# Rebalanced ternary-weight preparation between two engines, and a separately scheduled final tile with extra PSUM banks

A Trainium2 kernel in raw Bass, reviewed for correctness before it was run.

## The reference

~~~python
import numpy as np
import jax
import jax.numpy as jnp
def _softmax(x, axis=-1):
    return jax.nn.softmax(x, axis=axis)
def _gelu(x):
    return jax.nn.gelu(x, approximate=True)
def _silu(x):
    return jax.nn.silu(x)
def _sigmoid(x):
    return jax.nn.sigmoid(x)
def _layernorm(x, axis=-1, eps=1e-05):
    m = jnp.mean(x, axis=axis, keepdims=True)
    v = jnp.var(x, axis=axis, keepdims=True)
    return (x - m) / jnp.sqrt(v + eps)
def _scatter_add(tgt, idx, src, axis=0):
    return tgt.at[idx].add(src)
def _segment_sum(src, seg, n):
    return jax.ops.segment_sum(src, seg, n)
kernel_name = 'mk_adaln_ffn_d2_seqx_r4_a31564'
def setup_inputs(seed: int=0):
    np.random.seed(seed)
    _w = jnp.asarray
    def _rec_inputs():
        import jax
        import jax.numpy as jnp
        _rk = jax.random.key(seed)
        x = -7.109e-05 + 0.9999 * jax.random.normal(jax.random.fold_in(_rk, 1), (32, 64, 1024), jnp.float32)
        _lenS = 64 - jax.random.randint(jax.random.fold_in(_rk, 7), (32,), 0, max(1, 64 // 4) + 1, jnp.int32)
        _lenS2 = 64 - jax.random.randint(jax.random.fold_in(_rk, 8), (32,), 0, max(1, 64 // 4) + 1, jnp.int32)
        itok_B_0_15 = jax.random.randint(jax.random.fold_in(_rk, 11), (32,), 0, 16, jnp.int32)
        return (x, itok_B_0_15)
    x, itok_B_0_15 = _rec_inputs()
    def _L0_cond_setup():
        import jax, jax.numpy as jnp
        import numpy as np
        B, C, T = (64, 64, 1024)
        S, D = (16, 64)
        key = jax.random.key(seed)
        k1, k2, k3 = jax.random.split(key, 3)
        x = jax.random.normal(k1, (B, C, T), dtype=jnp.float32)
        condition = jax.random.randint(k2, (B,), 0, S, dtype=jnp.int64)
        bound = float(np.sqrt(6.0 / C))
        weights = jax.random.uniform(k3, (S, C, D), dtype=jnp.float32, minval=-bound, maxval=bound)
        return {'x': x, 'condition': condition, 'weights': weights}
    _L0_cond_all = _L0_cond_setup()
    _L0_cond_in = {k: v for k, v in _L0_cond_all.items() if k in ('weights',)}
    del _L0_cond_all
    def _L0_ffn_setup():
        import jax, jax.numpy as jnp
        import numpy as np
        THRESHOLD = 0.05
        def ternary_project(w, threshold=THRESHOLD, use_ste=True):
            reduce_axes = tuple(range(w.ndim - 1))
            scale = jnp.mean(jnp.abs(w), axis=reduce_axes, keepdims=True)
            ternary = jnp.where(jnp.abs(w) < threshold, 0.0, jnp.sign(w)) * scale
            if use_ste:
                return w + jax.lax.stop_gradient(ternary - w)
            return ternary
        key = jax.random.key(seed)
        kx, kw = jax.random.split(key)
        B, S, D, O = (8, 512, 1024, 1024)
        x = jax.random.normal(kx, (B, S, D), dtype=jnp.float32)
        w = jax.random.normal(kw, (D, O), dtype=jnp.float32) * 0.02
        b = jnp.zeros((O,), dtype=jnp.float32)
        return {'x': x, 'w': w, 'b': b}
    _L0_ffn_all = _L0_ffn_setup()
    _L0_ffn_in = {k: v for k, v in _L0_ffn_all.items() if k in ('w', 'b')}
    del _L0_ffn_all
    def _L1_cond_setup():
        import jax, jax.numpy as jnp
        import numpy as np
        NUM_CONDITIONS = 16
        IN_CH = 64
        OUT_CH = 64
        B = 64
        T = 1024
        key = jax.random.key(seed)
        k_x, k_w, k_c = jax.random.split(key, 3)
        x = jax.random.normal(k_x, (B, IN_CH, T), dtype=jnp.float32)
        bound = float(np.sqrt(6.0 / IN_CH))
        weights = jax.random.uniform(k_w, (NUM_CONDITIONS, IN_CH, OUT_CH), dtype=jnp.float32, minval=-bound, maxval=bound)
        condition = jax.random.randint(k_c, (B,), 0, NUM_CONDITIONS, dtype=jnp.int64)
        return {'x': x, 'weights': weights, 'condition': condition}
    _L1_cond_all = _L1_cond_setup()
    _L1_cond_in = {k: v for k, v in _L1_cond_all.items() if k in ('weights',)}
    del _L1_cond_all
    def _L1_ffn_setup():
        import jax, jax.numpy as jnp
        import numpy as np
        NF4_LEVELS = jnp.array([-1.0, -0.6961928009986877, -0.5250730514526367, -0.39491748809814453, -0.28444138169288635, -0.18477343022823334, -0.09105003625154495, 0.0, 0.07958029955625534, 0.16093020141124725, 0.24611230194568634, 0.33791524171829224, 0.44070982933044434, 0.5626170039176941, 0.7229568362236023, 1.0], dtype=jnp.float32)
        GROUP_SIZE = 64
        SCALING = 32.0 / 8.0
        key = jax.random.key(seed)
        k0, k1, k2, k3, k4, k5 = jax.random.split(key, 6)
        B, S, IN, OUT, R = (4, 512, 1024, 1024, 8)
        x = jax.random.normal(k0, (B, S, IN), dtype=jnp.float32)
        q_weight = jax.random.randint(k1, (OUT, IN), 0, 16, dtype=jnp.int32)
        q_scale = jax.random.uniform(k2, (OUT * IN // GROUP_SIZE,), dtype=jnp.float32, minval=0.005, maxval=0.05)
        bias = jax.random.normal(k3, (OUT,), dtype=jnp.float32) * 0.01
        lora_A = jax.random.normal(k4, (R, IN), dtype=jnp.float32) * 0.01
        lora_B = jax.random.normal(k5, (OUT, R), dtype=jnp.float32) * 0.01
        return {'x': x, 'q_weight': q_weight, 'q_scale': q_scale, 'bias': bias, 'lora_A': lora_A, 'lora_B': lora_B}
    _L1_ffn_all = _L1_ffn_setup()
    _L1_ffn_in = {k: v for k, v in _L1_ffn_all.items() if k in ('q_weight', 'q_scale', 'bias', 'lora_A', 'lora_B')}
    del _L1_ffn_all
    return {'x': x, 'itok_B_0_15': itok_B_0_15, 'L0_cond_weights': _L0_cond_in['weights'], 'L0_ffn_w': _L0_ffn_in['w'], 'L0_ffn_b': _L0_ffn_in['b'], 'L1_cond_weights': _L1_cond_in['weights'], 'L1_ffn_q_weight': _L1_ffn_in['q_weight'], 'L1_ffn_q_scale': _L1_ffn_in['q_scale'], 'L1_ffn_bias': _L1_ffn_in['bias'], 'L1_ffn_lora_A': _L1_ffn_in['lora_A'], 'L1_ffn_lora_B': _L1_ffn_in['lora_B']}
def reference(x, itok_B_0_15, L0_cond_weights, L0_ffn_w, L0_ffn_b, L1_cond_weights, L1_ffn_q_weight, L1_ffn_q_scale, L1_ffn_bias, L1_ffn_lora_A, L1_ffn_lora_B):
    import jax
    import jax.numpy as jnp
    def _L0_cond_ref(x, condition, weights):
        import jax, jax.numpy as jnp
        import numpy as np
        B, C, T = (64, 64, 1024)
        S, D = (16, 64)
        W = weights[condition]
        return jnp.einsum('bct,bcd->bdt', x, W)
    def _L0_ffn_ref(x, w, b):
        import jax, jax.numpy as jnp
        import numpy as np
        THRESHOLD = 0.05
        def ternary_project(w, threshold=THRESHOLD, use_ste=True):
            reduce_axes = tuple(range(w.ndim - 1))
            scale = jnp.mean(jnp.abs(w), axis=reduce_axes, keepdims=True)
            ternary = jnp.where(jnp.abs(w) < threshold, 0.0, jnp.sign(w)) * scale
            if use_ste:
                return w + jax.lax.stop_gradient(ternary - w)
            return ternary
        y = x @ ternary_project(w, threshold=THRESHOLD, use_ste=True)
        return y + b
    def _L1_cond_ref(x, weights, condition):
        import jax, jax.numpy as jnp
        import numpy as np
        NUM_CONDITIONS = 16
        IN_CH = 64
        OUT_CH = 64
        B = 64
        T = 1024
        W = weights[condition]
        return jnp.einsum('bct,bcd->bdt', x, W)
    def _L1_ffn_ref(x, q_weight, q_scale, bias, lora_A, lora_B):
        import jax, jax.numpy as jnp
        import numpy as np
        NF4_LEVELS = jnp.array([-1.0, -0.6961928009986877, -0.5250730514526367, -0.39491748809814453, -0.28444138169288635, -0.18477343022823334, -0.09105003625154495, 0.0, 0.07958029955625534, 0.16093020141124725, 0.24611230194568634, 0.33791524171829224, 0.44070982933044434, 0.5626170039176941, 0.7229568362236023, 1.0], dtype=jnp.float32)
        GROUP_SIZE = 64
        SCALING = 32.0 / 8.0
        OUT, IN = q_weight.shape
        w = NF4_LEVELS[q_weight].reshape(-1, GROUP_SIZE) * q_scale[:, None]
        w = w.reshape(OUT, IN).astype(x.dtype)
        base = jnp.einsum('bsi,oi->bso', x, w) + bias
        lora = jnp.einsum('bsr,or->bso', jnp.einsum('bsi,ri->bsr', x, lora_A), lora_B)
        return base + SCALING * lora
    x = x + _L0_ffn_ref(_L0_cond_ref(x, itok_B_0_15, L0_cond_weights), L0_ffn_w, L0_ffn_b)
    x = x + _L1_ffn_ref(_L1_cond_ref(x, L1_cond_weights, itok_B_0_15), L1_ffn_q_weight, L1_ffn_q_scale, L1_ffn_bias, L1_ffn_lora_A, L1_ffn_lora_B)
    return x
_drawn_inputs = setup_inputs
def setup_inputs(seed=0):
    import zlib
    import numpy as np
    out = dict(_drawn_inputs(seed))
    spreads = {'L0_ffn_b': (0.0, 0.1)}
    factors = {'L1_ffn_bias': 7.427}
    for name, (base, spread) in spreads.items():
        noise = np.random.default_rng([zlib.crc32(name.encode()), seed]).standard_normal(out[name].shape)
        drawn = base * np.exp(spread * noise) if base else spread * noise
        out[name] = jnp.asarray(drawn.astype(out[name].dtype))
    for name, factor in factors.items():
        out[name] = (out[name] * factor).astype(out[name].dtype)
    return out
~~~

## The kernel before

This version passed the check below.

~~~python
from contextlib import ExitStack
import numpy as np
import concourse.bass as bass
from concourse import mybir
F32 = mybir.dt.float32
F32R = mybir.dt.float32r
I32 = mybir.dt.int32
I8 = mybir.dt.int8
ALU = mybir.AluOpType
ACT = mybir.ActivationFunctionType
P = 128
BANK = 512
THRESHOLD = 0.05
LORA_SCALING = 32.0 / 8.0
NF4_LEVELS = [-1.0, -0.6961928009986877, -0.5250730514526367, -0.39491748809814453,
              -0.28444138169288635, -0.18477343022823334, -0.09105003625154495, 0.0,
              0.07958029955625534, 0.16093020141124725, 0.24611230194568634, 0.33791524171829224,
              0.44070982933044434, 0.5626170039176941, 0.7229568362236023, 1.0]
NF4_ZERO = 7
def line_through(a, level_a, b, level_b):
    f = np.float32
    want = (f(level_a), f(level_b))
    def near(v):
        up = down = f(v)
        yield up
        for _ in range(200):
            up, down = np.nextafter(up, f(9)), np.nextafter(down, f(-9))
            yield up
            yield down
    for slope in near((float(level_b) - float(level_a)) / (b - a)):
        for offset in near(float(level_a) - a * float(slope)):
            if all(f(q * float(slope) + float(offset)) == w for q, w in zip((a, b), want)):
                return float(slope), float(offset)
    raise ValueError("no such line")
def nf4_lines():
    lv = [np.float32(x) for x in NF4_LEVELS]
    z = NF4_ZERO
    above = [line_through(k, lv[z + k], k + 1, lv[z + k + 1]) for k in (1, 3, 5, 7)]
    below = [line_through(-k, -lv[z - k], -k - 1, -lv[z - k - 1]) for k in (1, 3, 5)]
    below.append((-0.5, 1.0 - 0.5 * z))
    for q in range(16):
        d = q - z
        up = max(0.0, *(np.float32(d * s + o) for s, o in above))
        down = max(0.0, *(np.float32(d * s + o) for s, o in below))
        assert np.float32(up) - np.float32(down) == lv[q]
    return above, below
def build(nc, x, itok, mix0, w0, b0, mix1, q_weight, q_scale, b1, lora_a, lora_b, out):
    B, C, T = x.shape
    NCOND = mix0.shape[0]
    G = q_scale.shape[0] * 64 // T // T * (T // 64)
    R = lora_a.shape[0]
    NT = B * C // P
    KB = T // P
    NH = T // BANK
    HB = KB // NH
    ND = KB * NH
    GH = G // NH
    NL = 4
    NC = NL - 1
    LR = 2
    assert C * 2 == P and NH == 2 and ND == NT and G == 16 and R == 8
    above, below = nf4_lines()
    x_v = x.rearrange("(t s) c f -> t (s c) f", s=2)
    out_v = out.rearrange("(t s) c f -> t (s c) f", s=2)
    w0_v = w0.rearrange("(k p) o -> k p o", p=P)
    q_v = q_weight.rearrange("(o p) (h i) -> o h p i", p=P, h=NH)
    scale_v = q_scale.rearrange("(o p g) -> p o g", p=P, g=G)
    lora_b_v = lora_b.rearrange("(o p) r -> p o r", p=P)
    with ExitStack() as ctx:
        def sb(name, shape, dt):
            return ctx.enter_context(nc.sbuf_tensor(name, shape, dt))
        def ps(name, shape):
            return ctx.enter_context(nc.psum_tensor(name, shape, F32))
        def sem(name):
            return ctx.enter_context(nc.semaphore(name))
        X = sb("X", [P, NT, T], F32)
        xin = sb("xin", [P, 2, T], F32)
        T0 = sb("T0", [P, KB, T], F32R)
        Wh = sb("Wh", [P, KB, T], F32R)
        Wl = sb("Wl", [P, KB, T], F32R)
        hh = sb("hh", [P, 2, KB, P], F32R)
        hl = sb("hl", [P, 2, KB, P], F32R)
        ys = sb("ys", [P, BANK], F32)
        yh = sb("yh", [P, NH, BANK], F32R)
        yl = sb("yl", [P, NH, BANK], F32R)
        col_scale = sb("col_scale", [P, T], F32)
        bias = sb("bias", [P, T], F32)
        mix_raw = sb("mix_raw", [P, P], F32)
        mix_h = sb("mix_h", [P, 2, P], F32R)
        mix_l = sb("mix_l", [P, 2, P], F32R)
        loraA = sb("loraA", [P, T], F32R)
        loraB = sb("loraB", [P, T], F32R)
        scales = sb("scales", [P, KB, G], F32)
        ident = sb("ident", [P, P], F32)
        q_raw = sb("q_raw", [P, BANK], I32)
        q_mid = sb("q_mid", [P, 2, BANK], I8)
        side_p = sb("side_p", [P, 2, BANK], F32)
        side_n = sb("side_n", [P, BANK], F32)
        tok = sb("tok", [1, B], I32)
        def w_raw(k):
            return X[:, NT - KB + k, :]
        ones = X[:, 7, 0:P]
        a_raw = X[:, 6, :]
        b_wide = X[:, 5, :].rearrange("p (o r) -> p o r", o=KB)
        b_raw = X[:, 4, 0:KB * R].rearrange("p (o r) -> p o r", o=KB)
        xT = [ps(f"xT{h}", [P, HB, P]) for h in range(NH)]
        acc = [ps(f"acc{n}", [P, BANK]) for n in range(NH)]
        z = ps("z", [P, BANK])
        wT = ps("wT", [P, HB, P])
        line = [ps(f"line{j}", [P, BANK]) for j in range(LR)]
        wT_flat = wT[:, :, :].rearrange("p b c -> p (b c)")
        xT_flat = xT[1][:, :, :].rearrange("p b c -> p (b c)")
        col_sum = [wT_flat, xT_flat]
        s_tok = sem("s_tok")
        s_xin = [sem(f"s_xin{k}") for k in range(2)]
        s_win = [sem(f"s_win{k}") for k in range(KB)]
        s_mixin = sem("s_mixin")
        s_b0 = sem("s_b0")
        s_b1 = sem("s_b1")
        s_scales = sem("s_scales")
        s_ain = sem("s_ain")
        s_bin = sem("s_bin")
        s_qin = sem("s_qin")
        s_out = sem("s_out")
        s_zero = sem("s_zero")
        s_ident = sem("s_ident")
        s_fill = sem("s_fill")
        s_settled = sem("s_settled")
        s_xb = sem("s_xb")
        s_xT = sem("s_xT")
        s_hh = sem("s_hh")
        s_hl = sem("s_hl")
        s_acc = sem("s_acc")
        s_ys = sem("s_ys")
        s_yh = sem("s_yh")
        s_ylt0 = sem("s_ylt0")
        s_yl0 = sem("s_yl0")
        s_yl1 = sem("s_yl1")
        s_mixh = sem("s_mixh")
        s_mixl = sem("s_mixl")
        s_z = sem("s_z")
        s_zs = sem("s_zs")
        s_res = sem("s_res")
        s_neg = sem("s_neg")
        s_T0 = sem("s_T0")
        s_sign = sem("s_sign")
        s_abs = sem("s_abs")
        s_abs2 = sem("s_abs2")
        s_sum = sem("s_sum")
        s_colsum = sem("s_colsum")
        s_colscale = sem("s_colscale")
        s_ah = sem("s_ah")
        s_al = sem("s_al")
        s_b4 = sem("s_b4")
        s_bT = sem("s_bT")
        s_loraB = sem("s_loraB")
        s_qmid = sem("s_qmid")
        s_line = sem("s_line")
        s_max = sem("s_max")
        s_lev = sem("s_lev")
        s_wn = sem("s_wn")
        s_wT = sem("s_wT")
        s_Wh = sem("s_Wh")
        s_Wl = sem("s_Wl")
        LAST = 2 * NT - 1
        sign_chunks = [2, 4, 6]
        abs_order = [0, 2, 1, 4, 3, 6, 5, 7]
        def need(eng, s, v):
            if not isinstance(v, int) or v > 0:
                eng.wait_ge(s, v)
        def tile_of(g, layer):
            return X[:, bass.ds(g - layer * NT, 1), :].rearrange("p a f -> p (a f)")
        def half_of(g, layer, n):
            return tile_of(g, layer)[:, n * BANK:(n + 1) * BANK]
        def exists(g):
            return not isinstance(g, int) or 0 <= g <= LAST
        def layer_of(g, layer):
            return g // NT if isinstance(g, int) else layer
        def has_piece(d, layer):
            return 0 <= d < ND if isinstance(d, int) else layer == 0
        def steps(eng, one, loop, start=None):
            for layer in range(2):
                first = layer * NT
                if start and layer == 0:
                    start()
                else:
                    one(first, 0, layer)
                    one(first + 1, 1, layer)
                with eng.Fori(first // 2 + 1, (first + NT) // 2 - 1) as i:
                    loop["i"] = i
                    for parity in range(2):
                        one(2 * i + parity, parity, layer)
                one(first + NT - 2, 0, layer)
                one(first + NT - 1, 1, layer)
        def half_index(g, off, parity, loop):
            if isinstance(g, int):
                return (g + off) // 2
            return loop["i"] + (parity + off) // 2
        block = ctx.enter_context(nc.Block())
        @block.sync
        def _(sp):
            loop = {}
            def load_x(g, parity, layer):
                need(sp, s_xT, NH * (g - 1))
                need(sp, s_xb, g - 1)
                if layer == 0:
                    src = x_v[bass.ds(g, 1)].rearrange("a p f -> p (a f)")
                else:
                    sp.wait_ge(s_res, NH * (g - NT + 1))
                    src = tile_of(g, layer)
                sp.dma_start(xin[:, parity, :], src).then_inc(s_xin[parity], 16)
            def load_mix(g, layer):
                need(sp, s_mixl, g)
                table = mix1 if layer else mix0
                for s in range(2):
                    c = sp.value_load(tok[0:1, bass.ds(2 * (g - layer * NT) + s, 1)],
                                      min_val=0, max_val=NCOND - 1)
                    sp.dma_start(mix_raw[s * C:(s + 1) * C, s * C:(s + 1) * C],
                                 table[bass.ds(c, 1)].rearrange("a c d -> c (a d)")
                                 ).then_inc(s_mixin, 16)
            def load_q(d, o, parity):
                need(sp, s_qmid, d)
                sp.dma_start(q_raw[:, :], q_v[bass.ds(o, 1), parity].rearrange("a p i -> p (a i)")
                             ).then_inc(s_qin, 16)
            def store(g):
                sp.wait_ge(s_res, NH * (g + 1))
                sp.dma_start(out_v[bass.ds(g - NT, 1)].rearrange("a p f -> p (a f)"),
                             tile_of(g, 1)).then_inc(s_out, 16)
            load_x(0, 0, 0)
            for k in range(KB):
                sp.dma_start(w_raw(k), w0_v[k]).then_inc(s_win[k], 16)
                if k == 1:
                    sp.dma_start(tok[:, :], itok.rearrange("(a b) -> a b", a=1)).then_inc(s_tok, 16)
            load_x(1, 1, 0)
            load_q(0, 0, 0)
            sp.wait_ge(s_tok, 16)
            sp.wait_ge(s_fill, 4)
            load_mix(0, 0)
            for r in range(4):
                sp.dma_start(a_raw[32 * r:32 * r + R, :], lora_a).then_inc(s_ain, 16)
            sp.dma_start(scales[:, :, :], scale_v).then_inc(s_scales, 16)
            def one(g, parity, layer):
                if exists(g + 2):
                    load_x(g + 2, parity, layer_of(g + 2, layer))
                if layer == 0 and isinstance(g, int) and g == NT - 2:
                    sp.wait_ge(s_xb, NT)
                    sp.dma_start(bias[:, :], b1.rearrange("(a f) -> a f", a=1).to_broadcast([P, T])
                                 ).then_inc(s_b1, 16)
                if exists(g + 1):
                    load_mix(g + 1, layer_of(g + 1, layer))
                if layer == 0 and not (isinstance(g, int) and g + 1 >= ND):
                    load_q(g + 1, half_index(g, 1, parity, loop), 1 - parity)
                if layer == 1 and not (isinstance(g, int) and g - 2 < NT):
                    store(g - 2)
            steps(sp, one, loop)
            store(LAST - 1)
            store(LAST)
            sp.wait_ge(s_out, 16 * NT)
        @block.gpsimd
        def _(pool):
            loop = {}
            def settle():
                pool.sem_inc(s_settled, 1)
            def add_bias(g, parity, layer):
                pool.wait_ge(s_xin[parity], 16 * ((g // 2 if isinstance(g, int) else loop["gi"])
                                                  + 1))
                if isinstance(g, int) and g == 0:
                    pool.wait_ge(s_b0, 16)
                if isinstance(g, int) and g == NT:
                    pool.wait_ge(s_b1, 16)
                settle()
                pool.tensor_tensor(tile_of(g, layer), xin[:, parity, :], bias[:, :], ALU.add
                                   ).then_inc(s_xb, 1)
            def low_y(g, n):
                pool.wait_ge(s_yh, NH * g + n + 1)
                settle()
                pool.tensor_tensor(yl[:, n, :], ys[:, :], yh[:, n, :].bitcast(F32), ALU.subtract
                                   ).then_inc(s_yl0, 1)
            def weight(d, parity, o):
                lev = side_p[:, parity, :]
                pool.wait_ge(s_max, 2 * NC * (d + 1))
                settle()
                pool.tensor_tensor(lev, lev, side_n[:, :], ALU.subtract).then_inc(s_lev, 1)
                pool.wait_ge(s_lev, d + 1)
                settle()
                sc = scales[:, bass.ds(o, 1), parity * GH:(parity + 1) * GH].rearrange(
                    "p a g -> p (a g)").unsqueeze(2).to_broadcast([P, GH, BANK // GH])
                lev3 = lev.rearrange("p (g i) -> p g i", g=GH)
                pool.tensor_tensor(lev3, lev3, sc, ALU.mult).then_inc(s_wn, 1)
            pool.memset(ident[:, :], 0.0).then_inc(s_zero, 1)
            pool.wait_ge(s_zero, 1)
            pool.affine_select(out=ident[:, :], in_=ident[:, :], compare_op=ALU.not_equal, fill=1.0,
                               base=0, pattern=[[-1, P]], channel_multiplier=1).then_inc(s_ident, 1)
            add_bias(0, 0, 0)
            for j in range(1, KB - 1):
                pool.wait_ge(s_abs, j + 1)
                if j == KB - 2:
                    pool.wait_ge(s_abs2, 1)
                if j == 1:
                    pool.tensor_tensor(col_scale[:, :], w_raw(abs_order[0]), w_raw(abs_order[1]),
                                       ALU.add).then_inc(s_sum, 1)
                else:
                    pool.wait_ge(s_sum, j - 1)
                    pool.tensor_tensor(col_scale[:, :], col_scale[:, :], w_raw(abs_order[j]),
                                       ALU.add).then_inc(s_sum, 1)
            pool.wait_ge(s_scales, 16)
            def one(g, parity, layer):
                if exists(g + 1):
                    loop["gi"] = half_index(g, 1, parity, loop)
                    add_bias(g + 1, 1 - parity, layer_of(g + 1, layer))
                if isinstance(g, int) and g == 0:
                    pool.wait_ge(s_xb, 2)
                    pool.wait_ge(s_ah, 1)
                    pool.tensor_tensor(loraA[64:P, :], a_raw[64:P, :], loraA[64:P, :].bitcast(F32),
                                       ALU.subtract).then_inc(s_al, 1)
                    pool.wait_ge(s_al, 1)
                if layer == 0:
                    if not (isinstance(g, int) and g == 0):
                        low_y(g, 0)
                    weight(g, parity, half_index(g, 0, parity, loop))
                    if not (isinstance(g, int) and g == 0):
                        low_y(g, 1)
            steps(pool, one, loop)
        @block.scalar
        def _(act):
            loop = {}
            def high_x(g, parity):
                for h in range(NH):
                    act.wait_ge(s_xT, NH * g + h + 1)
                    if h == 0:
                        need(act, s_acc, NH * (g - 1))
                    act.activation(hh[:, parity, h * HB:(h + 1) * HB, :], xT[h][:, :, :], ACT.Copy
                                   ).then_inc(s_hh, 1)
            def high_mix(g, parity):
                act.wait_ge(s_mixin, 32 * (g + 1))
                need(act, s_z, NH * (g - 1))
                act.activation(mix_h[:, parity, :], mix_raw[:, :], ACT.Copy).then_inc(s_mixh, 1)
            def high_y(g, n, layer):
                m = NH * g + n
                need(act, s_z, m - 1)
                if layer == 0 and not (isinstance(g, int) and g == 0):
                    act.wait_ge(s_ys, m - NH + 1)
                    src = ys[:, :]
                else:
                    act.wait_ge(s_acc, m + 1)
                    src = acc[n][:, :]
                act.activation(yh[:, n, :], src, ACT.Copy).then_inc(s_yh, 1)
            def lines(d, parity, start, stop):
                if start == 0:
                    act.wait_ge(s_qin, 16 * (d + 1))
                    need(act, s_line, 2 * NL * (d - 1))
                    act.activation(q_mid[:, parity, :], q_raw[:, :], ACT.Copy,
                                   bias=-float(NF4_ZERO)).then_inc(s_qmid, 1)
                    act.wait_ge(s_qmid, d + 1)
                for number in range(start, stop):
                    side, j = divmod(number, NL)
                    slope, offset = (above, below)[side][j]
                    if j == 0 and side == 0:
                        need(act, s_wT, d - 1)
                        dst = side_p[:, parity, :]
                    elif j == 0:
                        need(act, s_lev, d)
                        dst = side_n[:, :]
                    else:
                        c = NC * side + j - 1
                        need(act, s_max, 2 * NC * d + c - LR + 1)
                        if isinstance(d, int) and d == 0:
                            act.wait_ge(s_loraB, NH)
                        dst = line[c % LR][:, :]
                    act.activation(dst, q_mid[:, parity, :], ACT.Copy, scale=slope, bias=offset
                                   ).then_inc(s_line, 1)
            def high_w(d, parity, o):
                act.wait_ge(s_wT, d + 1)
                act.activation(Wh[:, parity * HB:(parity + 1) * HB, bass.ds(o * P, P)], wT[:, :, :],
                               ACT.Copy).then_inc(s_Wh, 1)
            act.dma_start(b_raw, lora_b_v).then_inc(s_bin, 16)
            act.dma_start(bias[:, :], b0.rearrange("(a f) -> a f", a=1).to_broadcast([P, T])
                          ).then_inc(s_b0, 16)
            high_x(0, 0)
            for k in abs_order:
                if k in sign_chunks:
                    act.wait_ge(s_win[k], 16)
                    act.activation(T0[:, k, :], w_raw(k), ACT.Sign).then_inc(s_sign, 1)
                    act.wait_ge(s_sign, sign_chunks.index(k) + 1)
                else:
                    act.wait_ge(s_T0, k + 1)
                if k == abs_order[-1]:
                    high_x(1, 1)
                act.activation(w_raw(k), w_raw(k), ACT.Abs).then_inc(s_abs, 1)
            def start():
                for n in range(NH):
                    high_y(0, n, 0)
                high_x(2, 0)
                high_mix(0, 0)
                for h in range(NH):
                    act.wait_ge(s_bT, h + 1)
                    act.activation(loraB[:, h * BANK:(h + 1) * BANK], line[h][:, :], ACT.Copy
                                   ).then_inc(s_loraB, 1)
                lines(0, 0, 0, 3)
                act.wait_ge(s_ain, 64)
                act.activation(loraA[:, :], a_raw, ACT.Copy).then_inc(s_ah, 1)
                lines(0, 0, 3, 6)
                for n in range(NH):
                    act.wait_ge(s_colsum, n + 1)
                    act.activation(col_scale[:, n * BANK:(n + 1) * BANK], col_sum[n], ACT.Copy,
                                   scale=1.0 / T).then_inc(s_colscale, 1)
                lines(0, 0, 6, 8)
                high_mix(1, 1)
                lines(1, 1, 0, 1)
                high_y(1, 0, 0)
                lines(1, 1, 1, 6)
                high_w(0, 0, 0)
                lines(1, 1, 6, 8)
                high_y(1, 1, 0)
            def one(g, parity, layer):
                if exists(g + 1):
                    high_x(g + 1, 1 - parity)
                high_mix(g, parity)
                if layer == 0:
                    lines(g, parity, 0, 4)
                high_y(g, 0, layer)
                if layer == 0:
                    lines(g, parity, 4, 6)
                if has_piece(g - 1, layer):
                    high_w(g - 1, 1 - parity, half_index(g, -1, parity, loop))
                if layer == 0:
                    lines(g, parity, 6, 8)
                high_y(g, 1, layer)
            steps(act, one, loop, start)
        @block.vector
        def _(dve):
            loop = {}
            def low_mix(g, parity):
                dve.wait_ge(s_mixh, g + 1)
                dve.tensor_tensor(mix_l[:, parity, :], mix_raw[:, :],
                                  mix_h[:, parity, :].bitcast(F32), ALU.subtract
                                  ).then_inc(s_mixl, 1)
            def low_x(g, parity):
                for h in range(NH):
                    dve.wait_ge(s_hh, NH * g + h + 1)
                    blocks = slice(h * HB, (h + 1) * HB)
                    dve.tensor_tensor(hl[:, parity, blocks, :], xT[h][:, :, :],
                                      hh[:, parity, blocks, :].bitcast(F32), ALU.subtract
                                      ).then_inc(s_hl, 1)
            def leave_y(g, n, layer):
                m = NH * g + n
                if isinstance(g, int) and g == 0:
                    dve.wait_ge(s_yh, n + 1)
                    dve.tensor_tensor(yl[:, n, :], acc[n][:, :], yh[:, n, :].bitcast(F32),
                                      ALU.subtract).then_inc(s_ylt0, 1)
                elif layer == 0:
                    dve.wait_ge(s_acc, m + 1)
                    need(dve, s_yl0, m - NH)
                    if isinstance(g, int) and g == 1:
                        dve.wait_ge(s_colscale, n + 1)
                    dve.tensor_tensor(ys[:, :], acc[n][:, :],
                                      col_scale[:, n * BANK:(n + 1) * BANK], ALU.mult
                                      ).then_inc(s_ys, 1)
                else:
                    dve.wait_ge(s_yh, m + 1)
                    dve.tensor_tensor(yl[:, n, :], acc[n][:, :], yh[:, n, :].bitcast(F32),
                                      ALU.subtract).then_inc(s_yl1, 1)
            def result(g, n, layer):
                dve.wait_ge(s_z, NH * g + n + 1)
                dve.wait_ge(s_xb, g + 1)
                t = half_of(g, layer, n)
                dve.tensor_tensor(t, t, z[:, :], ALU.add).then_inc(s_res, 1)
            def scale_z(n):
                dve.wait_ge(s_z, n + 1)
                dve.wait_ge(s_colscale, n + 1)
                dve.tensor_tensor(z[:, :], z[:, :], col_scale[:, n * BANK:(n + 1) * BANK],
                                  ALU.mult).then_inc(s_zs, 1)
                dve.wait_ge(s_zs, n + 1)
            def maxima(d, parity, start, stop):
                for c in range(start, stop):
                    side, j = divmod(c, NC)
                    dst = side_n[:, :] if side else side_p[:, parity, :]
                    dve.wait_ge(s_line, 2 * NL * d + NL * side + j + 2)
                    if j == 0:
                        ins = dve.scalar_tensor_tensor(dst, dst, 0.0, line[c % LR][:, :],
                                                       ALU.max, ALU.max)
                    else:
                        dve.wait_ge(s_max, 2 * NC * d + c)
                        ins = dve.tensor_tensor(dst, dst, line[c % LR][:, :], ALU.max)
                    ins.then_inc(s_max, 1)
            def low_w(d, parity, o):
                dve.wait_ge(s_Wh, d + 1)
                part = (slice(None), slice(parity * HB, (parity + 1) * HB), bass.ds(o * P, P))
                dve.tensor_tensor(Wl[part], wT[:, :, :], Wh[part].bitcast(F32), ALU.subtract
                                  ).then_inc(s_Wl, 1)
            for where, value in ((X[:, 5, :], 0.0), (mix_raw[:, :], 0.0), (ones, 1.0),
                                 (a_raw, 0.0)):
                dve.memset(where, value).then_inc(s_fill, 1)
            dve.wait_ge(s_bin, 16)
            dve.wait_ge(s_fill, 1)
            dve.tensor_scalar(b_raw, b_raw, LORA_SCALING, None, ALU.mult).then_inc(s_b4, 1)
            dve.wait_ge(s_b4, 1)
            for c in (0, 64):
                dve.tensor_copy(b_wide[:, :, c:c + R].bitcast(F32R), b_raw).then_inc(s_b4, 1)
            dve.wait_ge(s_b4, 3)
            for c in (32, 96):
                dve.tensor_tensor(b_wide[:, :, c:c + R], b_raw, b_wide[:, :, 0:R],
                                  ALU.subtract).then_inc(s_b4, 1)
            for k in range(KB):
                if k in sign_chunks:
                    dve.wait_ge(s_abs, abs_order.index(k) + 1)
                    dve.scalar_tensor_tensor(T0[:, k, :], w_raw(k), THRESHOLD,
                                             T0[:, k, :].bitcast(F32), ALU.is_ge, ALU.mult
                                             ).then_inc(s_T0, 1)
                else:
                    dve.wait_ge(s_win[k], 16)
                    dve.tensor_scalar(T0[:, k, :], w_raw(k), -THRESHOLD, None, ALU.is_le
                                      ).then_inc(s_neg, 1)
                    dve.wait_ge(s_neg, k + 1 - sum(c < k for c in sign_chunks))
                    dve.scalar_tensor_tensor(T0[:, k, :], w_raw(k), THRESHOLD,
                                             T0[:, k, :].bitcast(F32), ALU.is_ge, ALU.subtract
                                             ).then_inc(s_T0, 1)
                if k == 0:
                    low_x(0, 0)
            low_x(1, 1)
            def start():
                for n in range(NH):
                    leave_y(0, n, 0)
                dve.wait_ge(s_abs, KB)
                dve.tensor_tensor(w_raw(abs_order[-2]), w_raw(abs_order[-2]),
                                  w_raw(abs_order[-1]), ALU.add).then_inc(s_abs2, 1)
                low_x(2, 0)
                low_mix(0, 0)
                maxima(0, 0, 0, 4)
                leave_y(1, 0, 0)
                maxima(0, 0, 4, 6)
                scale_z(0)
                result(0, 0, 0)
                low_mix(1, 1)
                maxima(1, 1, 0, 4)
                low_w(0, 0, 0)
                maxima(1, 1, 4, 6)
                leave_y(1, 1, 0)
                scale_z(1)
            def one(g, parity, layer):
                if exists(g - 2):
                    result(g - 2, 1, layer_of(g - 2, layer))
                if exists(g + 1):
                    low_x(g + 1, 1 - parity)
                low_mix(g, parity)
                if layer == 0:
                    maxima(g, parity, 0, 1)
                leave_y(g, 0, layer)
                if layer == 0:
                    maxima(g, parity, 1, 2)
                if exists(g - 1):
                    result(g - 1, 0, layer_of(g - 1, layer))
                if layer == 0:
                    maxima(g, parity, 2, 4)
                if has_piece(g - 1, layer):
                    low_w(g - 1, 1 - parity, half_index(g, -1, parity, loop))
                if layer == 0:
                    maxima(g, parity, 4, 6)
                leave_y(g, 1, layer)
            steps(dve, one, loop, start)
            result(LAST - 1, 1, 1)
            result(LAST, 0, 1)
            result(LAST, 1, 1)
        @block.tensor
        def _(pe):
            loop = {}
            def turn_x(g, parity):
                pe.wait_ge(s_xin[parity], 16 * ((g // 2 if isinstance(g, int) else loop["gi"]) + 1))
                need(pe, s_hl, NH * g)
                for k in range(KB):
                    mm = pe.transpose(xT[k // HB][:, k % HB, :], xin[:, parity, k * P:(k + 1) * P],
                                      ident[:, :])
                    if k % HB == HB - 1:
                        mm.then_inc(s_xT, 1)
            def main(g, n, parity, layer):
                cols = slice(n * BANK, (n + 1) * BANK)
                before = layer_of(g - 1, layer)
                if isinstance(g, int) and g == 1:
                    pe.wait_ge(s_ylt0, n + 1)
                elif before == 0:
                    pe.wait_ge(s_ys, NH * (g - 2) + n + 1)
                else:
                    pe.wait_ge(s_yl1, NH * (g - 1 - NT) + n + 1)
                if n == 0:
                    pe.wait_ge(s_hl, NH * (g + 1))
                if layer == 0:
                    terms = [(hh, T0), (hl, T0)]
                else:
                    terms = [(hh, Wh), (hl, Wh), (hh, Wl)]
                for k in range(KB):
                    if isinstance(g, int) and g == NT and k % HB == 0:
                        pe.wait_ge(s_Wl, ND // NH * (n + 1) - 1 + k // HB)
                    for j, (a, b) in enumerate(terms):
                        mm = pe.matmul(acc[n][:, :], a[:, parity, k, :], b[:, k, cols],
                                       start=(k == 0 and j == 0),
                                       stop=(k == KB - 1 and j == len(terms) - 1))
                mm.then_inc(s_acc, 1)
            def main_first():
                pe.wait_ge(s_hl, NH)
                for k in range(KB):
                    if k == KB - 3:
                        turn_x(1, 1)
                    pe.wait_ge(s_T0, k + 1)
                    for n in range(NH):
                        for a in (hh, hl):
                            mm = pe.matmul(acc[n][:, :], a[:, 0, k, :],
                                           T0[:, k, n * BANK:(n + 1) * BANK],
                                           start=(k == 0 and a is hh),
                                           stop=(k == KB - 1 and a is hl))
                        if k == KB - 1:
                            mm.then_inc(s_acc, 1)
            def mix(g, n, parity, layer):
                m = NH * g + n
                need(pe, s_res, m)
                if isinstance(g, int) and g == 0:
                    pe.wait_ge(s_ylt0, n + 1)
                elif layer == 0:
                    pe.wait_ge(s_yl0, m - NH + 1)
                else:
                    pe.wait_ge(s_yl1, m - NH * NT + 1)
                if n == 0:
                    pe.wait_ge(s_mixl, g + 1)
                pe.matmul(z[:, :], mix_h[:, parity, :], yh[:, n, :], start=True, stop=False)
                pe.matmul(z[:, :], mix_h[:, parity, :], yl[:, n, :], start=False, stop=False)
                pe.matmul(z[:, :], mix_l[:, parity, :], yh[:, n, :], start=False, stop=True
                          ).then_inc(s_z, 1)
            def turn_w(d, parity, o):
                pe.wait_ge(s_wn, d + 1)
                need(pe, s_Wl, d)
                for j in range(HB):
                    k = parity * HB + j
                    pe.matmul(wT[:, j, :], side_p[:, parity, j * P:(j + 1) * P], ident[:, :],
                              is_transpose=True, start=True, stop=False)
                    mm = pe.matmul(wT[:, j, :], loraA[:, k * P:(k + 1) * P],
                                   loraB[:, bass.ds(o * P, P)], start=False, stop=True)
                mm.then_inc(s_wT, 1)
            pe.wait_ge(s_ident, 1)
            turn_x(0, 0)
            pe.wait_ge(s_b4, 5)
            for o in range(KB):
                mm = pe.transpose(line[o // HB][:, o % HB * P:(o % HB + 1) * P], b_wide[:, o, :],
                                  ident[:, :])
                if o % HB == HB - 1:
                    mm.then_inc(s_bT, 1)
            def start():
                main_first()
                turn_x(2, 0)
                main(1, 0, 1, 0)
                pe.wait_ge(s_sum, KB - 2)
                pe.wait_ge(s_fill, 3)
                pe.wait_ge(s_hl, NH * 3)
                for n in range(NH):
                    pe.matmul(col_sum[n], ones, col_scale[:, n * BANK:(n + 1) * BANK],
                              start=True, stop=True).then_inc(s_colsum, 1)
                mix(0, 0, 0, 0)
                main(1, 1, 1, 0)
                mix(0, 1, 0, 0)
                pe.wait_ge(s_colscale, NH)
                pe.wait_ge(s_loraB, NH)
                pe.wait_ge(s_al, 1)
                turn_w(0, 0, 0)
            def one(g, parity, layer):
                if exists(g + 1):
                    loop["gi"] = half_index(g, 1, parity, loop)
                    turn_x(g + 1, 1 - parity)
                main(g, 0, parity, layer)
                if exists(g - 1):
                    mix(g - 1, 0, 1 - parity, layer_of(g - 1, layer))
                if has_piece(g - 1, layer):
                    turn_w(g - 1, 1 - parity, half_index(g, -1, parity, loop))
                main(g, 1, parity, layer)
                if exists(g - 1):
                    mix(g - 1, 1, 1 - parity, layer_of(g - 1, layer))
            steps(pe, one, loop, start)
            mix(LAST, 0, LAST % 2, 1)
            mix(LAST, 1, LAST % 2, 1)
def kernel(**inputs):
    import numpy as _np
    import concourse.bacc as _bacc
    from concourse import mybir as _mybir
    from concourse.bass_utils import run_bass_kernel_spmd as _run
    names = ["x", "itok_B_0_15", "L0_cond_weights", "L0_ffn_w", "L0_ffn_b", "L1_cond_weights",
             "L1_ffn_q_weight", "L1_ffn_q_scale", "L1_ffn_bias", "L1_ffn_lora_A", "L1_ffn_lora_B"]
    nc = _bacc.Bacc("TRN2", target_bir_lowering=False, num_devices=1, dynamic_dma_scratch_size=1024)
    arrays, args = {}, []
    for name in names:
        a = _np.ascontiguousarray(inputs[name])
        arrays[f"in_{name}"] = a
        args.append(nc.dram_tensor(f"in_{name}", a.shape, _mybir.dt.from_np(a.dtype),
                                   kind="ExternalInput").ap())
    shape = arrays["in_x"].shape
    args.append(nc.dram_tensor("out_0", shape, _mybir.dt.float32, kind="ExternalOutput").ap())
    build(nc, *args)
    r = _run(nc, [arrays], core_ids=[0])
    return r.results[0]["out_0"]
~~~

## The change

The change shortens both ends of the kernel. At the start, the ternary projection of the first layer's weights alternates strictly: even chunks are thresholded on the vector engine, odd chunks go through Sign and Abs on the scalar engine, and `abs_order` and the place of `turn_x(1, 1)` follow that pairing. At the end, a `last()` routine on the scalar, vector and tensor engines replaces the final loop step. It uses PSUM banks that have become idle, so products need not queue for the one `z` bank, and it splits the last half tile into two 256-column parts that are computed and stored as they finish.

~~~diff
--- before.py
+++ after.py
@@ -109,8 +109,13 @@
         wT = ps("wT", [P, HB, P])
         line = [ps(f"line{j}", [P, BANK]) for j in range(LR)]
         wT_flat = wT[:, :, :].rearrange("p b c -> p (b c)")
         xT_flat = xT[1][:, :, :].rearrange("p b c -> p (b c)")
+        z_last = [z[:, :], xT[0][:, :, :].rearrange("p b c -> p (b c)"), xT_flat]
+        NP = 2
+        PART = BANK // NP
+        acc_part = [acc[1][:, 0:PART], line[0][:, 0:PART]]
+        z_part = [z[:, 0:PART], wT_flat[:, 0:PART]]
         col_sum = [wT_flat, xT_flat]
         s_tok = sem("s_tok")
         s_xin = [sem(f"s_xin{k}") for k in range(2)]
         s_win = [sem(f"s_win{k}") for k in range(KB)]
@@ -162,10 +167,9 @@
         s_wT = sem("s_wT")
         s_Wh = sem("s_Wh")
         s_Wl = sem("s_Wl")
         LAST = 2 * NT - 1
-        sign_chunks = [2, 4, 6]
-        abs_order = [0, 2, 1, 4, 3, 6, 5, 7]
+        abs_order = [k ^ 1 for k in range(KB)]
         def need(eng, s, v):
             if not isinstance(v, int) or v > 0:
                 eng.wait_ge(s, v)
         def tile_of(g, layer):
@@ -177,9 +181,9 @@
         def layer_of(g, layer):
             return g // NT if isinstance(g, int) else layer
         def has_piece(d, layer):
             return 0 <= d < ND if isinstance(d, int) else layer == 0
-        def steps(eng, one, loop, start=None):
+        def steps(eng, one, loop, start=None, last=None):
             for layer in range(2):
                 first = layer * NT
                 if start and layer == 0:
                     start()
@@ -190,9 +194,12 @@
                     loop["i"] = i
                     for parity in range(2):
                         one(2 * i + parity, parity, layer)
                 one(first + NT - 2, 0, layer)
-                one(first + NT - 1, 1, layer)
+                if last and layer == 1:
+                    last()
+                else:
+                    one(first + NT - 1, 1, layer)
         def half_index(g, off, parity, loop):
             if isinstance(g, int):
                 return (g + off) // 2
             return loop["i"] + (parity + off) // 2
@@ -253,10 +260,15 @@
                 if layer == 1 and not (isinstance(g, int) and g - 2 < NT):
                     store(g - 2)
             steps(sp, one, loop)
             store(LAST - 1)
-            store(LAST)
-            sp.wait_ge(s_out, 16 * NT)
+            done = 0
+            for j, width in enumerate([BANK] + [PART] * NP):
+                sp.wait_ge(s_res, NH * LAST + 1 + j)
+                sp.dma_start(out_v[NT - 1][:, done:done + width],
+                             tile_of(LAST, 1)[:, done:done + width]).then_inc(s_out, 16)
+                done += width
+            sp.wait_ge(s_out, 16 * (NT + NP))
         @block.gpsimd
         def _(pool):
             loop = {}
             def settle():
@@ -377,17 +389,17 @@
             act.dma_start(bias[:, :], b0.rearrange("(a f) -> a f", a=1).to_broadcast([P, T])
                           ).then_inc(s_b0, 16)
             high_x(0, 0)
             for k in abs_order:
-                if k in sign_chunks:
+                if k % 2:
                     act.wait_ge(s_win[k], 16)
                     act.activation(T0[:, k, :], w_raw(k), ACT.Sign).then_inc(s_sign, 1)
-                    act.wait_ge(s_sign, sign_chunks.index(k) + 1)
+                    act.wait_ge(s_sign, k // 2 + 1)
                 else:
                     act.wait_ge(s_T0, k + 1)
-                if k == abs_order[-1]:
+                act.activation(w_raw(k), w_raw(k), ACT.Abs).then_inc(s_abs, 1)
+                if k == KB - 1:
                     high_x(1, 1)
-                act.activation(w_raw(k), w_raw(k), ACT.Abs).then_inc(s_abs, 1)
             def start():
                 for n in range(NH):
                     high_y(0, n, 0)
                 high_x(2, 0)
@@ -425,9 +437,17 @@
                     high_w(g - 1, 1 - parity, half_index(g, -1, parity, loop))
                 if layer == 0:
                     lines(g, parity, 6, 8)
                 high_y(g, 1, layer)
-            steps(act, one, loop, start)
+            def last():
+                high_mix(LAST, LAST % 2)
+                high_y(LAST, 0, 1)
+                for q in range(NP):
+                    act.wait_ge(s_acc, NH * LAST + 2 + q)
+                    act.wait_ge(s_z, NH * LAST)
+                    act.activation(yh[:, 1, q * PART:(q + 1) * PART], acc_part[q], ACT.Copy
+                                   ).then_inc(s_yh, 1)
+            steps(act, one, loop, start, last)
         @block.vector
         def _(dve):
             loop = {}
             def low_mix(g, parity):
@@ -459,13 +479,13 @@
                 else:
                     dve.wait_ge(s_yh, m + 1)
                     dve.tensor_tensor(yl[:, n, :], acc[n][:, :], yh[:, n, :].bitcast(F32),
                                       ALU.subtract).then_inc(s_yl1, 1)
-            def result(g, n, layer):
+            def result(g, n, layer, bank=z[:, :]):
                 dve.wait_ge(s_z, NH * g + n + 1)
                 dve.wait_ge(s_xb, g + 1)
                 t = half_of(g, layer, n)
-                dve.tensor_tensor(t, t, z[:, :], ALU.add).then_inc(s_res, 1)
+                dve.tensor_tensor(t, t, bank, ALU.add).then_inc(s_res, 1)
             def scale_z(n):
                 dve.wait_ge(s_z, n + 1)
                 dve.wait_ge(s_colscale, n + 1)
                 dve.tensor_tensor(z[:, :], z[:, :], col_scale[:, n * BANK:(n + 1) * BANK],
@@ -501,18 +521,18 @@
             for c in (32, 96):
                 dve.tensor_tensor(b_wide[:, :, c:c + R], b_raw, b_wide[:, :, 0:R],
                                   ALU.subtract).then_inc(s_b4, 1)
             for k in range(KB):
-                if k in sign_chunks:
-                    dve.wait_ge(s_abs, abs_order.index(k) + 1)
+                if k % 2:
+                    dve.wait_ge(s_abs, k)
                     dve.scalar_tensor_tensor(T0[:, k, :], w_raw(k), THRESHOLD,
                                              T0[:, k, :].bitcast(F32), ALU.is_ge, ALU.mult
                                              ).then_inc(s_T0, 1)
                 else:
                     dve.wait_ge(s_win[k], 16)
                     dve.tensor_scalar(T0[:, k, :], w_raw(k), -THRESHOLD, None, ALU.is_le
                                       ).then_inc(s_neg, 1)
-                    dve.wait_ge(s_neg, k + 1 - sum(c < k for c in sign_chunks))
+                    dve.wait_ge(s_neg, k // 2 + 1)
                     dve.scalar_tensor_tensor(T0[:, k, :], w_raw(k), THRESHOLD,
                                              T0[:, k, :].bitcast(F32), ALU.is_ge, ALU.subtract
                                              ).then_inc(s_T0, 1)
                 if k == 0:
@@ -556,12 +576,29 @@
                     low_w(g - 1, 1 - parity, half_index(g, -1, parity, loop))
                 if layer == 0:
                     maxima(g, parity, 4, 6)
                 leave_y(g, 1, layer)
-            steps(dve, one, loop, start)
-            result(LAST - 1, 1, 1)
-            result(LAST, 0, 1)
-            result(LAST, 1, 1)
+            def low_part(q):
+                dve.wait_ge(s_yh, NH * LAST + 2 + q)
+                cols = slice(q * PART, (q + 1) * PART)
+                dve.tensor_tensor(yl[:, 1, cols], acc_part[q], yh[:, 1, cols].bitcast(F32),
+                                  ALU.subtract).then_inc(s_yl1, 1)
+            def result_part(q):
+                dve.wait_ge(s_z, NH * LAST + 2 + q)
+                t = half_of(LAST, 1, 1)[:, q * PART:(q + 1) * PART]
+                dve.tensor_tensor(t, t, z_part[q], ALU.add).then_inc(s_res, 1)
+            def last():
+                result(LAST - 2, 1, 1)
+                low_mix(LAST, LAST % 2)
+                leave_y(LAST, 0, 1)
+                result(LAST - 1, 0, 1, z_last[0])
+                result(LAST - 1, 1, 1, z_last[1])
+                low_part(0)
+                result(LAST, 0, 1, z_last[2])
+                low_part(1)
+                result_part(0)
+                result_part(1)
+            steps(dve, one, loop, start, last)
         @block.tensor
         def _(pe):
             loop = {}
             def turn_x(g, parity):
@@ -571,10 +608,11 @@
                     mm = pe.transpose(xT[k // HB][:, k % HB, :], xin[:, parity, k * P:(k + 1) * P],
                                       ident[:, :])
                     if k % HB == HB - 1:
                         mm.then_inc(s_xT, 1)
-            def main(g, n, parity, layer):
-                cols = slice(n * BANK, (n + 1) * BANK)
+            def main(g, n, parity, layer, bank=None, cols=None):
+                bank = acc[n][:, :] if bank is None else bank
+                cols = slice(n * BANK, (n + 1) * BANK) if cols is None else cols
                 before = layer_of(g - 1, layer)
                 if isinstance(g, int) and g == 1:
                     pe.wait_ge(s_ylt0, n + 1)
                 elif before == 0:
@@ -590,16 +628,16 @@
                 for k in range(KB):
                     if isinstance(g, int) and g == NT and k % HB == 0:
                         pe.wait_ge(s_Wl, ND // NH * (n + 1) - 1 + k // HB)
                     for j, (a, b) in enumerate(terms):
-                        mm = pe.matmul(acc[n][:, :], a[:, parity, k, :], b[:, k, cols],
+                        mm = pe.matmul(bank, a[:, parity, k, :], b[:, k, cols],
                                        start=(k == 0 and j == 0),
                                        stop=(k == KB - 1 and j == len(terms) - 1))
                 mm.then_inc(s_acc, 1)
             def main_first():
                 pe.wait_ge(s_hl, NH)
                 for k in range(KB):
-                    if k == KB - 3:
+                    if k == KB - 2:
                         turn_x(1, 1)
                     pe.wait_ge(s_T0, k + 1)
                     for n in range(NH):
                         for a in (hh, hl):
@@ -608,23 +646,28 @@
                                            start=(k == 0 and a is hh),
                                            stop=(k == KB - 1 and a is hl))
                         if k == KB - 1:
                             mm.then_inc(s_acc, 1)
-            def mix(g, n, parity, layer):
+            def mix(g, n, parity, layer, bank=None):
                 m = NH * g + n
-                need(pe, s_res, m)
+                if bank is None:
+                    need(pe, s_res, m)
+                    bank = z[:, :]
                 if isinstance(g, int) and g == 0:
                     pe.wait_ge(s_ylt0, n + 1)
                 elif layer == 0:
                     pe.wait_ge(s_yl0, m - NH + 1)
                 else:
                     pe.wait_ge(s_yl1, m - NH * NT + 1)
                 if n == 0:
                     pe.wait_ge(s_mixl, g + 1)
-                pe.matmul(z[:, :], mix_h[:, parity, :], yh[:, n, :], start=True, stop=False)
-                pe.matmul(z[:, :], mix_h[:, parity, :], yl[:, n, :], start=False, stop=False)
-                pe.matmul(z[:, :], mix_l[:, parity, :], yh[:, n, :], start=False, stop=True
-                          ).then_inc(s_z, 1)
+                mix_terms(bank, parity, n, slice(0, BANK))
+            def mix_terms(bank, parity, n, cols):
+                terms = [(mix_h, yh), (mix_h, yl), (mix_l, yh)]
+                for j, (a, b) in enumerate(terms):
+                    mm = pe.matmul(bank, a[:, parity, :], b[:, n, cols], start=(j == 0),
+                                   stop=(j == len(terms) - 1))
+                mm.then_inc(s_z, 1)
             def turn_w(d, parity, o):
                 pe.wait_ge(s_wn, d + 1)
                 need(pe, s_Wl, d)
                 for j in range(HB):
@@ -670,11 +713,23 @@
                     turn_w(g - 1, 1 - parity, half_index(g, -1, parity, loop))
                 main(g, 1, parity, layer)
                 if exists(g - 1):
                     mix(g - 1, 1, 1 - parity, layer_of(g - 1, layer))
-            steps(pe, one, loop, start)
-            mix(LAST, 0, LAST % 2, 1)
-            mix(LAST, 1, LAST % 2, 1)
+            def last():
+                parity = LAST % 2
+                main(LAST, 0, parity, 1)
+                mix(LAST - 1, 0, 1 - parity, 1)
+                mix(LAST - 1, 1, 1 - parity, 1, z_last[1])
+                for q in range(NP):
+                    main(LAST, 1, parity, 1, acc_part[q],
+                         slice(BANK + q * PART, BANK + (q + 1) * PART))
+                    if q == 0:
+                        mix(LAST, 0, parity, 1, z_last[2])
+                pe.wait_ge(s_res, NH * (LAST - 1) + 1)
+                for q in range(NP):
+                    pe.wait_ge(s_yl1, NH * (LAST - NT) + 2 + q)
+                    mix_terms(z_part[q], parity, 1, slice(q * PART, (q + 1) * PART))
+            steps(pe, one, loop, start, last)
 def kernel(**inputs):
     import numpy as _np
     import concourse.bacc as _bacc
     from concourse import mybir as _mybir
~~~

## The check

The check is the build for the chip, then a run in the instruction-level simulator with its race detector on. The run must end, and the outputs must be finite and agree with the reference within bounds. The ways it can end:

A. it passes
B. a data race: two accesses to the same memory (SBUF, PSUM or DRAM) that nothing orders, a PSUM bank conflict among them
C. a semaphore race: a wait that different increments can meet, or an increment or clear that is not ordered with a wait and can change what the wait sees
D. deadlock or hang: instructions wait on each other for ever, whether the build finds the cycle, the simulator stops, or the run times out
E. NaN or inf turns up in an output or on the way
F. wrong values: finite, but they differ from the reference by more than the check allows
G. a read of memory that was never written or still holds another tile's data, or an access out of bounds
H. the build refuses the kernel: no space, an operand or instruction that the hardware rules do not allow, or a check of the builder such as low-precision accumulation
I. the chip stops the program with an error

## The review, before the run

**Start, semaphores.** `abs_order` is now [1,0,3,2,5,4,7,6].
- Odd k is entry k of the Abs sequence, so `dve.wait_ge(s_abs, k)` waits for exactly that chunk. Sign is ordered before Abs by `act.wait_ge(s_sign, k // 2 + 1)` (1, 2, 3, 4), so the vector engine's read of T0 is covered.
- Even chunks increment `s_neg` to 1..4, matching `k // 2 + 1`. The scalar engine waits `s_T0 >= k + 1` before Abs overwrites the raw chunk.
- No cycle: T0(5) needs Abs(5), which needs only T0(0) and T0(2). The scalar engine stops in `high_x(1, 1)` after Abs(7). The tensor engine reaches `turn_x(1, 1)` after T0(5), and T0(6) and T0(7) need nothing later than Abs(7).

**Column sum.** Pool adds chunks 1, 0, 3, 2, 5, 4 at `s_abs` 2..6. The vector engine folds chunk 6 into chunk 7 after `s_abs >= 8`, and Pool takes chunk 7 after `s_abs2`. All eight are counted once. The vector engine's earlier read of chunk 7 precedes its overwrite through `s_T0` 8, `s_acc`, `s_yh` and `leave_y(0, n)`.

**Tail, counts (LAST = 31).**
- `s_acc`: `main(31,0)` 63, parts 64 and 65. The scalar engine waits `NH * LAST + 2 + q` = 64, 65.
- `s_yh`: 63, then 64 and 65, matching `low_part`.
- `s_yl1`: `leave_y(30,1)` 30, `leave_y(31,0)` 31, parts 32 and 33. The tensor engine waits 30 for both main parts, 31 for `mix(31,0)`, and 32 and 33 for the last products.
- `s_z`: 61, 62, 63, 64, 65 in tensor order. The vector engine consumes them in that order.
- `s_res`: 60 through 65. The stores wait 62, then 63, 64, 65.
- `s_out`: 15 full stores plus 3 partial ones is 18 = `NT + NP`. Widths 512+256+256 cover the row.

**Tail, reused PSUM banks.** This area deserves the least trust.
- `xT[0]` and `xT[1]`: the last transpose is tile 31. `main(31,0)` waits `s_hl >= 64`, so both readers are done before `mix(30,1)` and `mix(31,0)` write there. Skipping the `s_res` wait is therefore safe.
- `line[0]`: the last vector read counts into `s_max` 96, which Pool awaits before `s_wn` 16. `turn_w(15)` waits for that on the tensor engine, long before part 1.
- `wT`: `main(16,1)` waits up to `s_Wl >= 16`, after both `high_w(15)` and `low_w(15)`.
- `z`: `pe.wait_ge(s_res, NH * (LAST - 1) + 1)` = 61 is `result(30,0)`, the last reader.
- `acc[1]`: part 0 waits `s_yl1 >= 30`, the last read of tile 30.
- The two parts lie in different banks (`acc[1]`/`line[0]`, `z`/`wT`). The tensor engine can write part 1 while part 0 is read without a bank collision. The Trainium skill's PSUM page says a starting matmul clears the written bits of the whole bank, and no second open group shares one here.

**yh and yl.** `yh[:,0]` waits `s_z >= 61` inside `high_y`. Both parts of `yh[:,1]` wait `s_z >= 62`, which is `mix(30,1)`. The `yl` writes follow through `s_yh`.

**Tail, progress.** `low_part(1)` sits behind `result(31,0)`, which needs `s_z` 63. `mix(31,0)` needs only `s_yl1` 31 and `s_mixl` 32, both earlier on the vector engine. The final products need `s_res` 61 and `s_yl1` 33, both reachable.

**Other checks.**
- `result_part` has no `s_xb` wait, but `result(31,0)` already waited for 32 on the same engine.
- Weight columns are 512:768 and 768:1024. Shapes are [128,256] throughout, with float32r operands as before.
- The partial stores read column ranges disjoint from those still being written.
- Pool and the load side of SP have no work in the replaced step that is lost.
- Numerics: only the column-sum order changes, and the Sign form already served other chunks.

Chances: A 92%, B 3%, C 1%, D 1%, E 0.5%, F 1%, G 0.5%, H 1%, I 0%.
Forecast: A.

## The result

The version passed the check.

## Which parts matter

Each of these was run through the same check:

- the change without its part at lines 612 to 676 (from `def mix(g, n, parity, layer):`) of the kernel before: deadlocked ("DeadlockException: Deadlock detected! / simulate(): machine quiescent with 8 timeline(s) still parked — deadlock: /   core 0 I-1327: parked on SemWait { wait: SyncWait { sync_type: semaphore, id: 127, ant_name: Some("s_acc"), wait_mode: sem_ge_imm, wait_value: Some(65), wait_reg: None }, receive_overhead_ns: 4 }")

## Why

**The `s_acc` count, which a run decides.** Before the change, every tile adds two to `s_acc`, so 32 tiles give 64. The new tensor `last()` calls `main(LAST, 0, ...)` for 63, then `main` for each of the two parts for 64 and 65. The scalar engine waits `act.wait_ge(s_acc, NH * LAST + 2 + q)`, which is 64 and then 65.

The run without lines 612 to 676 keeps the scalar and vector `last()` but returns the tensor engine to its old ending, which stops at 64. The printed wait is for `s_acc` at 65, and only the scalar wait with q = 1 asks for that value. In code order it stands after the q = 0 copy. On the tensor side nothing after `main(31, 1)` raises `s_acc`. This is starvation, not a ring of waits. By reading, the vector engine then parks at `low_part(1)` (`s_yh` 65) and the store at `s_res` 64; the message does not print those.

**Transpose banks.** `mix` skips `need(pe, s_res, m)` when a bank is passed, so something else must free `xT[0]` and `xT[1]`. `main(31, 0)` does it with `pe.wait_ge(s_hl, NH * (g + 1))` = 64. The last `low_x` has then read both banks, and it had itself waited on the scalar copy through `s_hh`. By reading, the products' own `s_yl1` waits, 30 and 31, also come after `low_x(31, 1)` in the vector engine's code order, so that `main` is not their sole cover.

**`line[0]` and `wT`.** Pool's `s_max` wait of 96 before piece 15 covers the last read of `line[0]`. `turn_w(15)` passes `s_wn` 16 on the tensor engine, and the tail follows in program order. For `wT`, `main(16, 1)` waits `s_Wl` 15 and then 16.

**`z`.** `pe.wait_ge(s_res, NH * (LAST - 1) + 1)` is 61, the increment of `result(30, 0)`, which is the last whole-bank read of `z`. A wait of 60 would name `result(29, 1)` instead. By reading, the `s_yl1` wait of 32 that follows is also met after `result(30, 0)` in the vector engine's code order, so 61 is not shown to be the sole cover (not run).

**Split parts.** `acc_part` uses `acc[1]` and `line[0]`; `z_part` uses `z` and `wT`. Each is a separate 512-column fp32 tensor, so one bank. The tensor engine fills the second part while the others read the first. Two halves of one bank could put a write and a read in the same bank × quadrant at once, which the Trainium skill's PSUM page lists as a collision (not run).

**`yh[:, 1]` and `yl[:, 1]`.** Both scalar copies wait `act.wait_ge(s_z, NH * LAST)` = 62, which is `mix(30, 1)`, the last reader of the old contents. `low_part` follows through `s_yh` 64 and 65, and the last products through `s_yl1` 32 and 33. By reading, the `s_acc` waits of 64 and 65 beside it are also met after `mix(30, 1)` in the tensor engine's code order, so `s_z` 62 is not shown to be the sole cover (not run).

**The start.** `abs_order = [k ^ 1 for k in range(KB)]` puts odd chunk k at position k − 1, so `dve.wait_ge(s_abs, k)` means exactly that its Abs is done. In plain order the same wait would be one short, and the threshold could read the signed weight (not run). Pool adds chunks 1, 0, 3, 2, 5, 4 and then chunk 7, into which the vector engine has folded chunk 6.

**Stores.** The waits are 63, 64 and 65 on `s_res`; widths 512, 256 and 256 cover the row, and `s_out` reaches 16 × 18.

**Not settled.** The full run passed with the race detector on, which supports these orderings together. The one part left out tests only that the engines' tails must change together. No run tests a single wait, the start's rebalancing alone, or whether the kernel became faster.

## On a chip

A simulator pass does not show how the overlapping tail behaves on silicon, where by the Trainium skill's PSUM page a bank collision ends the run with an error status and can give wrong data. By the code, the two parts lie in different banks and each reused bank is freed by a semaphore. No chip run is shown, and the timing gain rests on nothing shown.

## The review in hindsight

The review was right. The deciding step was the tail count, "`s_acc`: `main(31,0)` 63, parts 64 and 65", set against the scalar waits of 64 and 65. The run with the tensor part left out parks on exactly that 65. It also asked of each borrowed bank who read it last and named the wait that covers it, which is what skipping `s_res` in `mix` called for.

One small imprecision: for `line[0]` it says "the last vector read counts into `s_max` 96". `maxima` reads `line[c % LR]`, so the last read of `line[0]` is c = 4, increment 95; increment 96 belongs to `line[1]`. The wait for 96 covers both, so the conclusion stands.

## What to carry to other kernels

When a last trip is peeled and split into more pieces, recount every semaphore on every engine that takes part. Here one extra product raised the final `s_acc` from 64 to 65, and leaving the tensor side unchanged starved the scalar engine. When an idle PSUM bank is borrowed and the usual wait is skipped, name the bank's last reader and the earlier wait on the writing engine that covers it. Put parts that are written and read at the same time in different banks.
